# Two transformer blocks with self-attention, cross-attention and feed-forward, fp32

A Trainium2 kernel in raw Bass, and a series of changes to it. Each change is traced through the code, then its result is given.

`setup` loads the weights and builds the modulation tables and folded context weights; `layer` then runs once per block, writing `x_mid` and then `out`. Each layer makes 16 rounds of two sequences, with one `nc.Fori` loop per engine. TensorE does the products and transposes into four two-bank PSUM tensors `lin`, `sc`, `tr` and `tok`; ScalarE empties `lin` and computes exponentials, VectorE does statistics, maxima, rotation, normalising by the softmax sums and residuals, and GpSimd computes inverse roots and bias sums. Tensors in `arena` are carved at fixed offsets and reused every round. Within a layer, ordering between engines, and from a VectorE instruction to one that reads its result, comes from counted semaphores whose per-round targets come from `Count` or from expressions in `i`.

## The inputs

The reference program's inputs, by name, type and shape:

~~~text
x: float32 [32, 100, 256]
cond_1024: float32 [32, 256]
ctx_768: float32 [32, 361, 192]
L0_xcond_W_ada: float32 [256, 1536]
L0_xcond_b_ada: float32 [1536]
L0_xcond_W_qkv: float32 [256, 768]
L0_xcond_b_qkv: float32 [768]
L0_xcond_W_proj: float32 [256, 256]
L0_xcond_b_proj: float32 [256]
L0_xcond_W_ctx: float32 [192, 256]
L0_xcond_b_ctx: float32 [256]
L0_xcond_W_q: float32 [256, 256]
L0_xcond_W_k: float32 [256, 256]
L0_xcond_W_v: float32 [256, 256]
L0_xcond_W_out: float32 [256, 256]
L0_xcond_b_out: float32 [256]
L0_xcond_W_fc1: float32 [256, 1024]
L0_xcond_b_fc1: float32 [1024]
L0_xcond_W_fc2: float32 [1024, 256]
L0_xcond_b_fc2: float32 [256]
L1_xcond_ln1_w: float32 [256]
L1_xcond_ln1_b: float32 [256]
L1_xcond_g1_w: float32 [256, 256]
L1_xcond_g1_b: float32 [256]
L1_xcond_b1_w: float32 [256, 256]
L1_xcond_b1_b: float32 [256]
L1_xcond_ln2_w: float32 [256]
L1_xcond_ln2_b: float32 [256]
L1_xcond_g2_w: float32 [256, 256]
L1_xcond_g2_b: float32 [256]
L1_xcond_b2_w: float32 [256, 256]
L1_xcond_b2_b: float32 [256]
L1_xcond_sa_wq: float32 [256, 1024]
L1_xcond_sa_wkv: float32 [256, 2048]
L1_xcond_sa_wo: float32 [1024, 256]
L1_xcond_sa_bo: float32 [256]
L1_xcond_ca_lnc_w: float32 [192]
L1_xcond_ca_lnc_b: float32 [192]
L1_xcond_ca_wq: float32 [256, 1024]
L1_xcond_ca_wkv: float32 [192, 2048]
L1_xcond_ca_wo: float32 [1024, 256]
L1_xcond_ca_bo: float32 [256]
L1_xcond_ff_w1: float32 [256, 1024]
L1_xcond_ff_b1: float32 [1024]
L1_xcond_ff_w2: float32 [1024, 256]
L1_xcond_ff_b2: float32 [256]
~~~

## The kernel

This version passes the check below.

~~~python
from contextlib import ExitStack
import numpy as np
import concourse.bass as bass
from concourse import mybir
F32 = mybir.dt.float32
ALU = mybir.AluOpType
ACT = mybir.ActivationFunctionType
AX_X = mybir.AxisListType.X
P = 128
B, N, D = 32, 100, 256
M, DC = 361, 192
H = 16
FF = 4 * D
PAIR = 2
ROUNDS = B // PAIR
T = PAIR * N
C = D // P
CF = FF // P
KC = 96
CC = DC // KC
MP = 121
MCH = [(m, min(MP, M - m)) for m in range(0, M, MP)]
NM = len(MCH)
HD = [D // H, 64]
WIDTH = [H * d for d in HD]
CW = [w // P for w in WIDTH]
EPS = [1e-6, 1e-5]
SCALE = [d ** -0.5 for d in HD]
SELF_HEADS = 4
BANK = 512
HEADS_OF = {"self": SELF_HEADS, "cross": 1}
KEYS_OF = {"self": N, "cross": M}
GROUPS_OF = {k: PAIR * H // n for k, n in HEADS_OF.items()}
GROUPS = sum(GROUPS_OF.values())
TOK_PARTS = [1, 2]
TOK_JOBS = [PAIR * (2 * parts + 3) for parts in TOK_PARTS]
NORMS = [3, 4]
ROT = 4
ROTATIONS = 3 * CW[1] // ROT + PAIR * CW[1] // 2
SWAP = [(p + 16) % 32 for p in range(32)]
VECTOR_MARKS = [3 * 4 + 2 * PAIR * TOK_PARTS[0],
                3 * 4 + 3 * PAIR * NM + 2 * PAIR * TOK_PARTS[1] + 3 * ROTATIONS]
COLS = [("b_ada", 12), ("b_qkv", 6), ("b_ctx", 2), ("b_fc1_0", 8), ("b_fc1_1", 8), ("ln_w", 4), ("ln_b", 4),
        ("g_b", 4), ("beta_b", 4), ("lnc_w", 2), ("lnc_b", 2), ("mask", 8)]
ROWS = 6
def lin_order(L):
    cw, banks = CW[L], TOK_PARTS[L]
    ctx_k = [("ctx_k", PAIR * cw)]
    ctx_t = [("ctx_t", PAIR * CC)]
    sorts = (ctx_k if L == 0 else []) + [("t0", C), ("q", cw), ("k", cw), ("v", PAIR * banks)]
    sorts += (ctx_t + ctx_k if L == 1 else []) + [("ctx_v0", NM * banks), ("ctx_v1", NM * banks)]
    sorts += [("o1", PAIR * banks), ("t1", C), ("q2", cw), ("o2", PAIR * banks), ("t2", C), ("f1", CF)]
    first, n = {}, 0
    for name, count in sorts:
        first[name] = n
        n += count
    assert n % 2 == 0
    return first, n
class Count:
    def __init__(self, i, per, start=0):
        self.i, self.per, self.start, self.n = i, per, start, 0
    def at(self, n):
        return self.i * self.per + (self.start + n)
    def next(self):
        self.n += 1
        return self.at(self.n)
    def end(self):
        assert self.n == self.per, (self.n, self.per)
def group_heads(kind, g):
    if kind == "cross":
        return g // H, [g % H]
    b, q = divmod(g, H // SELF_HEADS)
    first = q // 2 * 2 * SELF_HEADS + q % 2
    return b, list(range(first, first + 2 * SELF_HEADS, 2))
def spread(ap, shape):
    return ap.rearrange("p (m o) -> p m o", o=1).broadcast_to(shape)
def two_blocks(nc, a, out):
    with ExitStack() as ctx:
        def sb(name, shape):
            return ctx.enter_context(nc.sbuf_tensor(name, list(shape), F32))
        def sem(name):
            return ctx.enter_context(nc.semaphore(name))
        lin, sc, tr, tok = (ctx.enter_context(nc.psum_tensor(n, [P, 2, BANK], F32)) for n in ("lin", "sc", "tr", "tok"))
        w1 = {n: sb("w1_" + n, a["w1_" + n].shape) for n in ("q", "k", "v", "o", "cq", "ck", "cv", "co", "f1", "f2")}
        cols = sb("cols_sb", [P, sum(n for _, n in COLS)])
        ident, rows = sb("ident_sb", [P, P]), sb("rows_sb", [N, ROWS, D])
        cos, sin = sb("cos_sb", [P, M]), sb("sin_sb", [P, M])
        mods = [sb("mod0", [P, 12, B]), sb("mod1", [P, 8, B])]
        modcur = sb("modcur", [P, 12, PAIR])
        derived = sb("derived", [P, 3, C])
        half = sb("half", [P, 2 * NM])
        norm = {n: sb(n, s) for n, s in (("stats", [P, 6, 6]), ("mv", [P, 6, 2]), ("veps", [P, 6]), ("rstd", [P, 6]))}
        soft = {n: sb(n, [N, PAIR, H]) for n in ("negmax", "sums", "rinv")}
        arena = sb("arena", [P, ARENA])
        used = [0]
        def carve(p, *shape):
            n = int(np.prod(shape))
            ap = arena[0:p, used[0]:used[0] + n]
            used[0] += n
            assert used[0] <= ARENA, used[0]
            dims = "abcd"[:len(shape)]
            if len(shape) > 1:
                ap = ap.rearrange(f"p ({' '.join(dims)}) -> p {' '.join(dims)}", **dict(zip(dims, shape)))
            return ap
        at, pos = {}, 0
        for name, n in COLS:
            at[name] = cols[:, pos:pos + n]
            pos += n
        at["bq"], at["b_ck"], at["b_cv"] = derived[:, 0], derived[:, 1], derived[:, 2]
        x_mid = nc.dram_tensor("x_mid", [B, N, D], F32, kind="Internal").ap()
        w1_loaded = sem("w1_loaded")
        w0 = {n: carve(P, *a["w0_" + n].shape[1:]) for n in ("qkv", "o", "cq", "co", "f1", "f2")}
        w0["ck"], w0["cv"] = carve(KC, CC, D), carve(KC, CC, D)
        layer0_start = used[0]
        setup(nc, sem, carve, a, at, w0, w1, cols, ident, rows, cos, sin, mods, derived, half, lin, sc, tr, w1_loaded)
        used[0] = layer0_start
        layer(nc, 0, sem, carve, a, at, w0, a["x"], x_mid, ident, rows, mods[0], modcur, half, norm, soft,
              lin, sc, tr, tok, cos, sin, w1_loaded)
        used[0] = 0
        layer(nc, 1, sem, carve, a, at, w1, x_mid, out, ident, rows, mods[1], modcur, half, norm, soft,
              lin, sc, tr, tok, cos, sin, w1_loaded)
ARENA = 28900
def setup(nc, sem, carve, a, at, w0, w1, cols, ident, rows, cos, sin, mods, derived, half, lin, sc, tr, w1_loaded):
    wada, wmod = carve(P, C, 12 * P), carve(P, 4, C, D)
    wctxT, wk, wv = carve(P, C, DC), carve(P, C, D), carve(P, C, D)
    condT, silu_c, gain = carve(P, C, B), carve(P, C, B), carve(P, 2, C, B)
    vectors_loaded, factors_loaded, rest_loaded = sem("vectors_loaded"), sem("factors_loaded"), sem("rest_loaded")
    silu_done, folded_out = sem("silu_done"), sem("folded_out")
    mod0_ready, mod1_ready, fold_ready, bias_ready = (sem(n) for n in ("mod0_ready", "mod1_ready", "fold_ready", "bias_ready"))
    step = sem("setup_step")
    with nc.Block() as block:
        @block.sync
        def _(sp):
            sp.dma_start(condT, a["condT"]).then_inc(vectors_loaded, 16)
            sp.dma_start(cols[:], a["cols"]).then_inc(vectors_loaded, 16)
            for dst, name in ((wada, "wada"), (wmod, "wmod"), (wctxT, "wctxT"), (wk, "w0_k"), (wv, "w0_v")):
                sp.dma_start(dst, a[name]).then_inc(factors_loaded, 16)
            loads = [(w0[n], a["w0_" + n]) for n in ("qkv", "o", "cq", "co", "f1", "f2")]
            loads += [(ident[:], a["ident"]), (cos[:], a["cos"]), (sin[:], a["sin"]),
                      (rows[:], a["rows"].partition_broadcast(N))]
            for dst, src in loads:
                sp.dma_start(dst, src).then_inc(rest_loaded, 16)
            for name, dst in w1.items():
                sp.dma_start(dst[:], a["w1_" + name]).then_inc(w1_loaded, 16)
            sp.wait_ge(rest_loaded, 16 * len(loads))
        @block.scalar
        def _(act):
            act.wait_ge(vectors_loaded, 32)
            nc.scalar.activation(silu_c, condT, ACT.Silu).then_inc(silu_done, 1)
            act.wait_ge(fold_ready, 1)
            for bank, dst in enumerate((w0["ck"], w0["cv"])):
                nc.scalar.copy(dst, sc[0:KC, bank, 0:CC * D].rearrange("p (c n) -> p c n", c=CC)).then_inc(folded_out, 1)
            act.wait_ge(folded_out, 2)
        @block.tensor
        def _(pe):
            pe.wait_ge(silu_done, 1)
            pe.wait_ge(factors_loaded, 80)
            for m in range(12):
                for c in range(C):
                    mm = nc.tensor.matmul(lin[:, 0, m * B:(m + 1) * B], wada[:, c, m * P:(m + 1) * P],
                                          silu_c[:, c, :], start=(c == 0), stop=(c == C - 1))
            mm.then_inc(mod0_ready, 1)
            for k in range(4):
                for m in range(C):
                    o = (k * C + m) * B
                    for c in range(C):
                        mm = nc.tensor.matmul(lin[:, 1, o:o + B], wmod[:, k, c, m * P:(m + 1) * P],
                                              condT[:, c, :], start=(c == 0), stop=(c == C - 1))
            mm.then_inc(mod1_ready, 1)
            for bank, w in enumerate((wk, wv)):
                for r in range(CC):
                    for c in range(C):
                        mm = nc.tensor.matmul(sc[0:KC, bank, r * D:(r + 1) * D], wctxT[:, c, r * KC:(r + 1) * KC],
                                              w[:, c, :], start=(c == 0), stop=(c == C - 1))
            mm.then_inc(fold_ready, 1)
            for j, w in enumerate((wk, wv)):
                for m in range(C):
                    for c in range(C):
                        mm = nc.tensor.matmul(tr[:, 0, C * j + m:C * j + m + 1], w[:, c, m * P:(m + 1) * P],
                                              at["b_ctx"][:, c:c + 1], start=(c == 0), stop=(c == C - 1))
            mm.then_inc(bias_ready, 1)
        @block.vector
        def _(dve):
            done = [0]
            def then_wait(ins):
                done[0] += 1
                ins.then_inc(step, 1)
                dve.wait_ge(step, done[0])
            then_wait(nc.vector.memset(half[:], -0.5))
            dve.wait_ge(vectors_loaded, 32)
            then_wait(nc.vector.tensor_scalar(derived[:, 0], at["b_qkv"][:, 0:C], SCALE[0], None, ALU.mult))
            dve.wait_ge(mod0_ready, 1)
            then_wait(nc.vector.tensor_tensor(mods[0][:], lin[:, 0, 0:12 * B].rearrange("p (m b) -> p m b", b=B),
                                              spread(at["b_ada"], [P, 12, B]), ALU.add))
            for s in range(3):
                scale = mods[0][:, 4 * s + C:4 * s + 2 * C, :]
                then_wait(nc.vector.tensor_scalar(scale, scale, 1.0, None, ALU.add))
            dve.wait_ge(mod1_ready, 1)
            for k in range(2):
                g, beta = (lin[:, 1, j * C * B:(j + 1) * C * B].rearrange("p (m b) -> p m b", b=B) for j in (2 * k, 2 * k + 1))
                of = {n: spread(at[n][:, k * C:(k + 1) * C], [P, C, B]) for n in ("g_b", "ln_w", "ln_b", "beta_b")}
                shift, scale = mods[1][:, 4 * k:4 * k + C, :], mods[1][:, 4 * k + C:4 * k + 2 * C, :]
                then_wait(nc.vector.tensor_tensor(gain[:, 0], g, of["g_b"], ALU.add))
                then_wait(nc.vector.tensor_scalar(gain[:, 0], gain[:, 0], 1.0, None, ALU.add))
                then_wait(nc.vector.tensor_tensor(scale, gain[:, 0], of["ln_w"], ALU.mult))
                then_wait(nc.vector.tensor_tensor(gain[:, 1], gain[:, 0], of["ln_b"], ALU.mult))
                then_wait(nc.vector.tensor_tensor(shift, beta, gain[:, 1], ALU.add))
                then_wait(nc.vector.tensor_tensor(shift, shift, of["beta_b"], ALU.add))
            dve.wait_ge(bias_ready, 1)
            then_wait(nc.vector.tensor_copy(derived[:, 1:3], tr[:, 0, 0:2 * C].rearrange("p (j c) -> p j c", c=C)))
def layer(nc, L, sem_of, carve, a, at, w, x_src, x_dst, ident, rows, mod, modcur, half, norm, soft,
          lin, sc, tr, tok, cos, sin, w1_loaded):
    hd, cw, width, parts = HD[L], CW[L], WIDTH[L], TOK_PARTS[L]
    stats, mv, veps, rstd = (norm[n] for n in ("stats", "mv", "veps", "rstd"))
    negmax, sums, rinv = (soft[n] for n in ("negmax", "sums", "rinv"))
    J, LIN = lin_order(L)
    TOK = TOK_JOBS[L]
    QS = cw if L == 0 else cw // ROT
    QREADY = 2 * cw if L == 0 else ROTATIONS
    part_heads = H // parts
    part_cols = width // parts
    part_chunks = cw // parts
    w_q = w["qkv"][:, :, 0:D] if L == 0 else w["q"]
    w_k = w["qkv"][:, :, D:2 * D] if L == 0 else w["k"]
    w_v = w["qkv"][:, :, 2 * D:3 * D] if L == 0 else w["v"]
    row = 3 * L
    def sem(name):
        return sem_of(f"{name}_{L}")
    x_in = carve(N, PAIR, D)
    x_now = carve(N, PAIR, D)
    x_bias = carve(N, PAIR, D)
    xn = carve(N, PAIR, D)
    hT = carve(P, C, T)
    qT, kT = carve(P, cw, T), carve(P, cw, T)
    v_self = carve(N, PAIR, width)
    kc = carve(P, PAIR, cw, M)
    vc = carve(MP, PAIR, NM, width)
    ctxT = carve(KC, PAIR, CC, M)
    prob = carve(N, 2, 400)
    probT = carve(MP, 2, 400)
    o_tok = carve(N, PAIR, width)
    oT = carve(P, cw, T)
    if L == 0:
        qmask = carve(P, cw, P // hd, T)
        gT = carve(P, CF, T)
    else:
        gT = qT
        ctx_in = carve(MP, PAIR * NM, DC)
        swapped = carve(P, ROT * T)
    x_loaded, ctx_loaded, x_stored = sem("x_loaded"), sem("ctx_loaded"), sem("x_stored")
    x_in_free, ctx_free = sem("x_in_free"), sem("ctx_free")
    lin_ready, lin_out = sem("lin_ready"), sem("lin_out")
    tok_ready, tok_out = sem("tok_ready"), sem("tok_out")
    sc_ready, max_ready, prob_ready = sem("sc_ready"), sem("max_ready"), sem("prob_ready")
    tr_ready, probT_ready = sem("tr_ready"), sem("probT_ready")
    var_ready, rstd_ready, xn_ready = sem("var_ready"), sem("rstd_ready"), sem("xn_ready")
    bias_added, mod_ready = sem("bias_added"), sem("mod_ready")
    q_ready = sem("q_ready")
    cleared, step, stats_seen = sem("cleared"), sem("vector_step"), sem("stats_seen")
    ctx_dmas = PAIR if L == 0 else 2 * PAIR
    with nc.Block() as block:
        @block.sync
        def _(sp):
            if L == 1:
                sp.wait_ge(w1_loaded, 16 * len(w))
                sp.wait_ge(cleared, 1)
            with nc.Fori(0, ROUNDS, engines=[sp.engine]) as i:
                sp.wait_ge(ctx_free, i + 1)
                for b in range(PAIR):
                    if L == 0:
                        sp.dma_start(ctxT[:, b], a["ctxT"][bass.ds(i * PAIR + b, 1)].rearrange("o p c m -> (o p) c m"))\
                          .then_inc(ctx_loaded, 16)
                    else:
                        src = a["ctx"][bass.ds(i * PAIR + b, 1)].rearrange("o m d -> (o m) d")
                        whole, rest = MCH[-1]
                        sp.dma_start(ctx_in[:, b * NM:b * NM + NM - 1, :],
                                     src[0:whole].rearrange("(t p) d -> p t d", p=MP)).then_inc(ctx_loaded, 16)
                        sp.dma_start(ctx_in[0:rest, b * NM + NM - 1, :], src[whole:M]).then_inc(ctx_loaded, 16)
                sp.wait_ge(x_in_free, i + 1)
                sp.dma_start(x_in, x_src[bass.ds(i * PAIR, PAIR)].rearrange("b n d -> n b d")).then_inc(x_loaded, 16)
                sp.wait_ge(tok_out, i * TOK + (2 + TOK))
                sp.dma_start(x_dst[bass.ds(i * PAIR, PAIR)].rearrange("b n d -> n b d"), x_now).then_inc(x_stored, 16)
            sp.wait_ge(x_stored, 16 * ROUNDS)
        @block.gpsimd
        def _(pool):
            pool.sem_inc(x_in_free, 1)
            pool.sem_inc(ctx_free, 1)
            with nc.Fori(0, ROUNDS, engines=[pool.engine]) as i:
                roots = Count(i, NORMS[L])
                pool.wait_ge(lin_out, i * LIN + 2)
                n_mod = mod.shape[1]
                nc.gpsimd.tensor_copy(modcur[:, 0:n_mod, :], mod[:, :, bass.ds(i * PAIR, PAIR)]).then_inc(mod_ready, 1)
                def inverse_root(p, n):
                    pool.wait_ge(var_ready, roots.next())
                    nc.gpsimd.tensor_tensor(rstd[0:p, 0:n], veps[0:p, 0:n], half[0:p, 0:n], ALU.pow).then_inc(rstd_ready, 1)
                def add_bias(src, r):
                    nc.gpsimd.tensor_tensor(x_bias, src, rows[:, r:r + 1, :].broadcast_to([N, PAIR, D]), ALU.add)\
                      .then_inc(bias_added, 1)
                inverse_root(N, PAIR)
                pool.wait_ge(tok_out, i * TOK + 2)
                pool.wait_ge(x_loaded, i * 16 + 16)
                add_bias(x_in, row)
                pool.wait_ge(xn_ready, i * 6 + 2)
                pool.wait_ge(bias_added, i * 3 + 1)
                pool.sem_inc(x_in_free, 1)
                if L == 1:
                    inverse_root(MP, PAIR * NM)
                for stage in (1, 2):
                    inverse_root(N, PAIR)
                    add_bias(x_now, row + stage)
                roots.end()
        @block.scalar
        def _(act):
            act.sem_inc(lin_out, 2)
            with nc.Fori(0, ROUNDS, engines=[act.engine]) as i:
                filled = Count(i, LIN)
                maxima = Count(i, GROUPS)
                def filled_bank():
                    n = filled.n
                    act.wait_ge(lin_ready, filled.next())
                    return lin[:, n % 2]
                def evict_modulated(stage):
                    s = 2 * C * (stage if L == 0 else stage // 2)
                    for c in range(C):
                        ps = filled_bank()
                        if stage == 0 and c == 0:
                            act.wait_ge(mod_ready, i + 1)
                        for b in range(PAIR):
                            ins = nc.scalar.activation(hT[:, c, b * N:(b + 1) * N], ps[:, b * N:(b + 1) * N], ACT.Identity,
                                                       bias=modcur[:, s + c, b:b + 1], scale=modcur[:, s + C + c, b:b + 1])
                        ins.then_inc(lin_out, 1)
                def evict_chunks(dst, n, scale, bias=None):
                    for c in range(cw):
                        ps = filled_bank()
                        if bias is None:
                            nc.scalar.activation(dst[:, c, :], ps[:, 0:n], ACT.Copy, scale=scale).then_inc(lin_out, 1)
                        else:
                            nc.scalar.activation(dst[:, c, :], ps[:, 0:n], ACT.Identity, scale=scale,
                                                 bias=bias[:, c:c + 1]).then_inc(lin_out, 1)
                def evict_context_keys():
                    for b in range(PAIR):
                        evict_chunks(kc[:, b], M, 1.0, at["b_ck"] if L == 0 else None)
                def evict_context_values(b):
                    for t, (_, mn) in enumerate(MCH):
                        for h in range(parts):
                            ps = filled_bank()
                            nc.scalar.copy(vc[0:mn, b, t, h * part_cols:(h + 1) * part_cols], ps[0:mn, 0:part_cols])\
                              .then_inc(lin_out, 1)
                def probabilities(kind):
                    keys = KEYS_OF[kind]
                    for g in range(GROUPS_OF[kind]):
                        n = maxima.n
                        b, hs = group_heads(kind, g)
                        act.wait_ge(max_ready, maxima.next())
                        for k, h in enumerate(hs):
                            ins = nc.scalar.activation(prob[:, n % 2, k * keys:(k + 1) * keys],
                                                       sc[0:N, n % 2, k * keys:(k + 1) * keys], ACT.Exp,
                                                       bias=negmax[:, b, h:h + 1], accum_out=sums[:, b, h:h + 1])
                        ins.then_inc(prob_ready, 1)
                def evict_attention(bias):
                    for b in range(PAIR):
                        for h in range(parts):
                            ps = filled_bank()[:, 0:part_chunks * N].rearrange("p (c n) -> p c n", n=N)
                            dst = oT[:, h * part_chunks:(h + 1) * part_chunks, b * N:(b + 1) * N]
                            if bias is None:
                                ins = nc.scalar.copy(dst, ps)
                            else:
                                for c in range(part_chunks):
                                    ins = nc.scalar.activation(dst[:, c], ps[:, c], ACT.Identity, bias=bias[:, c:c + 1])
                            ins.then_inc(lin_out, 1)
                if L == 0:
                    evict_context_keys()
                evict_modulated(0)
                evict_chunks(qT, T, SCALE[L], at["bq"] if L == 0 else None)
                evict_chunks(kT, T, 1.0, at["b_qkv"][:, C:2 * C] if L == 0 else None)
                for b in range(PAIR):
                    for h in range(parts):
                        ps = filled_bank()
                        nc.scalar.copy(v_self[:, b, h * part_cols:(h + 1) * part_cols], ps[0:N, 0:part_cols])\
                          .then_inc(lin_out, 1)
                if L == 1:
                    for b in range(PAIR):
                        for c in range(CC):
                            ps = filled_bank()
                            nc.scalar.activation(ctxT[:, b, c, :], ps[0:KC, 0:M], ACT.Identity,
                                                 bias=at["lnc_b"][0:KC, c:c + 1],
                                                 scale=at["lnc_w"][0:KC, c:c + 1]).then_inc(lin_out, 1)
                    evict_context_keys()
                evict_context_values(0)
                evict_context_values(1)
                probabilities("self")
                evict_attention(at["b_qkv"][:, 2 * C:3 * C] if L == 0 else None)
                evict_modulated(1)
                evict_chunks(qT, T, SCALE[L])
                probabilities("cross")
                evict_attention(at["b_cv"] if L == 0 else None)
                evict_modulated(2)
                for m in range(CF):
                    ps = filled_bank()
                    nc.scalar.activation(gT[:, m, :], ps[:, 0:T], ACT.Gelu_apprx_tanh if L == 0 else ACT.Gelu,
                                         bias=at[f"b_fc1_{L}"][:, m:m + 1]).then_inc(lin_out, 1)
                filled.end()
                maxima.end()
        @block.vector
        def _(dve):
            if L == 1:
                nc.vector.memset(ctx_in, 0.0)
            nc.vector.memset(tr[:], 0.0).then_inc(cleared, 1)
            dve.sem_inc(tok_out, 2)
            with nc.Fori(0, ROUNDS, engines=[dve.engine]) as i:
                marks = Count(i, VECTOR_MARKS[L])
                toks = Count(i, TOK)
                groups = Count(i, GROUPS)
                roots = Count(i, NORMS[L])
                rows_done = Count(i, 6)
                chunks = Count(i, QREADY)
                def mark(ins):
                    ins.then_inc(step, 1)
                    return marks.next()
                def normalise(src, dst, p, n, done):
                    first = [mark(nc.vector.bn_stats(stats[0:p, s, :], src[:, s])) for s in range(n)]
                    dve.wait_ge(step, first[-1])
                    dve.sem_inc(stats_seen, 1)
                    for s in range(n):
                        last = mark(nc.vector.bn_aggr(mv[0:p, s, :], stats[0:p, s, :]))
                    dve.wait_ge(step, last)
                    nc.vector.tensor_scalar(veps[0:p, 0:n], mv[0:p, 0:n, 1], EPS[L], None, ALU.add).then_inc(var_ready, 1)
                    dve.wait_ge(rstd_ready, roots.next())
                    for s in range(n):
                        done(nc.vector.tensor_scalar(dst[:, s], src[:, s], mv[0:p, s, 0:1], rstd[0:p, s:s + 1],
                                                     ALU.subtract, ALU.mult))
                def normalise_rows(src):
                    def done(ins):
                        ins.then_inc(xn_ready, 1)
                        rows_done.next()
                    normalise(src, xn, N, PAIR, done)
                def mask_queries(name):
                    for c in range(cw):
                        dve.wait_ge(lin_out, i * LIN + (2 + J[name] + c + 1))
                        nc.vector.tensor_tensor(qmask[:, c], qT[:, c:c + 1, :].broadcast_to([P, P // hd, T]),
                                                spread(at["mask"], [P, P // hd, T]), ALU.mult).then_inc(q_ready, 1)
                        chunks.next()
                def rotate(buf, last_job, reps, n):
                    def runs(ap):
                        return ap.rearrange("p (r n) -> p r n", n=n)
                    def table(t):
                        return t[:, 0:n].unsqueeze(1).broadcast_to([P, reps, n])
                    sw = swapped[:, 0:reps * n]
                    dve.wait_ge(lin_out, i * LIN + (2 + last_job + 1))
                    by_sin = mark(nc.vector.tensor_tensor(runs(sw), runs(buf), table(sin), ALU.mult))
                    dve.wait_ge(step, by_sin)
                    mark(nc.vector.tensor_tensor(runs(buf), runs(buf), table(cos), ALU.mult))
                    shuffled = mark(nc.vector.stream_shuffle(sw, sw, SWAP))
                    dve.wait_ge(step, shuffled)
                    nc.vector.tensor_tensor(buf, buf, sw, ALU.add).then_inc(q_ready, 1)
                    dve.wait_ge(q_ready, chunks.next())
                def rotate_tokens(dst, name):
                    for c in range(0, cw, ROT):
                        rotate(dst[:, c:c + ROT, :].rearrange("p c t -> p (c t)"), J[name] + c + ROT - 1, ROT * PAIR, N)
                def attend(kind):
                    heads, keys, total = HEADS_OF[kind], KEYS_OF[kind], GROUPS_OF[kind]
                    g0 = groups.n
                    part_groups = part_heads // heads
                    for s in range(total + 3):
                        if s < total:
                            n = g0 + s
                            b, hs = group_heads(kind, s)
                            dve.wait_ge(sc_ready, groups.next())
                            nc.vector.tensor_reduce(negmax[:, b, hs[0]:hs[-1] + 1:2],
                                                    sc[0:N, n % 2, 0:heads * keys].rearrange("p (h k) -> p h k", h=heads),
                                                    AX_X, ALU.max, negate=True).then_inc(max_ready, 1)
                        if 1 <= s <= total:
                            n = g0 + s - 1
                            p, used = (N, heads * N) if kind == "self" else (MP, NM * N)
                            dve.wait_ge(tr_ready, groups.at(n + 1))
                            nc.vector.tensor_copy(probT[0:p, n % 2, 0:used], tr[0:p, n % 2, 0:used]).then_inc(probT_ready, 1)
                        if s >= 3 and (s - 2) % part_groups == 0:
                            b, part = divmod((s - 2) // part_groups - 1, parts)
                            hs = slice(part * part_heads, (part + 1) * part_heads)
                            bank = toks.n % 2
                            dve.wait_ge(tok_ready, toks.next())
                            inverted = mark(nc.vector.reciprocal(rinv[:, b, hs], sums[:, b, hs]))
                            dve.wait_ge(step, inverted)
                            nc.vector.tensor_tensor(
                                o_tok[:, b, part * part_cols:(part + 1) * part_cols].rearrange("p (h d) -> p h d", d=hd),
                                tok[0:N, bank, 0:part_cols].rearrange("p (h d) -> p h d", d=hd),
                                spread(rinv[:, b, hs], [N, part_heads, hd]), ALU.mult).then_inc(tok_out, 1)
                def add_residual(stage):
                    dve.wait_ge(bias_added, i * 3 + (stage + 1))
                    if stage == 0:
                        dve.wait_ge(x_stored, i * 16)
                    for b in range(PAIR):
                        bank = toks.n % 2
                        dve.wait_ge(tok_ready, toks.next())
                        nc.vector.tensor_tensor(x_now[:, b], tok[0:N, bank, 0:D], x_bias[:, b], ALU.add).then_inc(tok_out, 1)
                    dve.wait_ge(tok_out, toks.at(toks.n + 2))
                dve.wait_ge(x_loaded, i * 16 + 16)
                normalise_rows(x_in)
                if L == 0:
                    mask_queries("q")
                else:
                    dve.wait_ge(ctx_loaded, i * (16 * ctx_dmas) + 16 * ctx_dmas)
                    normalise(ctx_in, ctx_in, MP, PAIR * NM, mark)
                    rotate_tokens(qT, "q")
                    rotate_tokens(kT, "k")
                    for b in range(PAIR):
                        for c in range(0, cw, 2):
                            rotate(kc[:, b, c:c + 2, :].rearrange("p c t -> p (c t)"), J["ctx_k"] + b * cw + c + 1, 2, M)
                attend("self")
                add_residual(0)
                normalise_rows(x_now)
                if L == 0:
                    mask_queries("q2")
                else:
                    rotate_tokens(qT, "q2")
                attend("cross")
                add_residual(1)
                normalise_rows(x_now)
                add_residual(2)
                for count in (marks, toks, groups, roots, rows_done, chunks):
                    count.end()
        @block.tensor
        def _(pe):
            if L == 1:
                pe.wait_ge(w1_loaded, 16 * len(w))
            pe.wait_ge(cleared, 1)
            with nc.Fori(0, ROUNDS, engines=[pe.engine], hint_back_edge=True) as i:
                jobs = Count(i, LIN)
                toks = Count(i, TOK)
                groups = Count(i, GROUPS)
                def free_lin():
                    n = jobs.n
                    pe.wait_ge(lin_out, jobs.next())
                    return lin[:, n % 2]
                def free_tok():
                    n = toks.n
                    pe.wait_ge(tok_out, toks.next())
                    return tok[:, n % 2]
                def evicted(name, count):
                    pe.wait_ge(lin_out, i * LIN + (2 + J[name] + count))
                def normalised_to_features(stage):
                    for c in range(C):
                        ps = free_lin()
                        for b in range(PAIR):
                            if c == 0:
                                pe.wait_ge(xn_ready, i * 6 + (PAIR * stage + b + 1))
                            mm = nc.tensor.transpose(ps[:, b * N:(b + 1) * N], xn[:, b, c * P:(c + 1) * P], ident[0:N, 0:N])
                        mm.then_inc(lin_ready, 1)
                def project(wt, m, src, n, chunks):
                    ps = free_lin()
                    for c in range(chunks):
                        mm = nc.tensor.matmul(ps[:, 0:n], wt[:, c, m * P:(m + 1) * P], src[:, c, :],
                                              start=(c == 0), stop=(c == chunks - 1))
                    mm.then_inc(lin_ready, 1)
                def context_keys():
                    for b in range(PAIR):
                        if L == 1:
                            evicted("ctx_t", (b + 1) * CC)
                        for m in range(cw):
                            project(w["ck"], m, ctxT[:, b], M, CC)
                def context_values(b):
                    for m0, mn in MCH:
                        for h in range(parts):
                            ps = free_lin()
                            for c in range(CC):
                                mm = nc.tensor.matmul(ps[0:mn, 0:part_cols], ctxT[:, b, c, m0:m0 + mn],
                                                      w["cv"][:, c, h * part_cols:(h + 1) * part_cols],
                                                      start=(c == 0), stop=(c == CC - 1))
                            mm.then_inc(lin_ready, 1)
                def head_scores(kind, out_ps, b, h):
                    tokens = slice(b * N, (b + 1) * N)
                    if L == 0:
                        c, j = divmod(h, P // hd)
                        q, r = qmask[:, c, j, tokens], slice(0, P)
                    else:
                        c, r = h * hd // P, slice(h * hd % P, h * hd % P + hd)
                        q = qT[r, c, tokens]
                    k = kT[r, c, tokens] if kind == "self" else kc[r, b, c, :]
                    return nc.tensor.matmul(out_ps, q, k, start=True, stop=True)
                def attend(kind):
                    heads, keys, total = HEADS_OF[kind], KEYS_OF[kind], GROUPS_OF[kind]
                    g0 = groups.n
                    part_groups = part_heads // heads
                    for s in range(total + 2):
                        if s < total:
                            n = g0 + s
                            b, hs = group_heads(kind, s)
                            for k, h in enumerate(hs):
                                mm = head_scores(kind, sc[0:N, n % 2, k * keys:(k + 1) * keys], b, h)
                            mm.then_inc(sc_ready, 1)
                            groups.next()
                        if 1 <= s <= total:
                            n = g0 + s - 1
                            pe.wait_ge(prob_ready, groups.at(n + 1))
                            if kind == "self":
                                tiles = [(k * N, N) for k in range(heads)]
                            else:
                                tiles = MCH
                            for t, (m0, mn) in enumerate(tiles):
                                mm = nc.tensor.transpose(tr[0:mn, n % 2, t * N:(t + 1) * N], prob[:, n % 2, m0:m0 + mn],
                                                         ident[0:N, 0:N])
                            mm.then_inc(tr_ready, 1)
                        if s >= 2:
                            g = s - 2
                            n = g0 + g
                            b, hs = group_heads(kind, g)
                            if g % part_groups == 0:
                                ps = free_tok()
                            pe.wait_ge(probT_ready, groups.at(n + 1))
                            for k, h in enumerate(hs):
                                o = h % part_heads * hd
                                f = slice(h * hd, (h + 1) * hd)
                                if kind == "self":
                                    mm = nc.tensor.matmul(ps[0:N, o:o + hd], probT[0:N, n % 2, k * N:(k + 1) * N],
                                                          v_self[:, b, f], start=True, stop=True)
                                else:
                                    for t, (_, mn) in enumerate(MCH):
                                        mm = nc.tensor.matmul(ps[0:N, o:o + hd], probT[0:mn, n % 2, t * N:(t + 1) * N],
                                                              vc[0:mn, b, t, f], start=(t == 0), stop=(t == NM - 1))
                            if (g + 1) % part_groups == 0:
                                mm.then_inc(tok_ready, 1)
                def attention_to_features():
                    before = toks.n - PAIR * parts
                    for b in range(PAIR):
                        for h in range(parts):
                            ps = free_lin()
                            pe.wait_ge(tok_out, toks.at(2 + before + b * parts + h + 1))
                            for c in range(part_chunks):
                                f = (h * part_chunks + c) * P
                                mm = nc.tensor.transpose(ps[:, c * N:(c + 1) * N], o_tok[:, b, f:f + P], ident[0:N, 0:N])
                            mm.then_inc(lin_ready, 1)
                def to_rows(name, per_seq, src, wt, chunks):
                    for b in range(PAIR):
                        ps = free_tok()
                        evicted(name, (b + 1) * per_seq if per_seq else CF)
                        for c in range(chunks):
                            mm = nc.tensor.matmul(ps[0:N, 0:D], src[:, c, b * N:(b + 1) * N], wt[:, c, :],
                                                  start=(c == 0), stop=(c == chunks - 1))
                        mm.then_inc(tok_ready, 1)
                if L == 0:
                    pe.wait_ge(ctx_loaded, i * (16 * ctx_dmas) + 16 * ctx_dmas)
                    context_keys()
                normalised_to_features(0)
                evicted("t0", C)
                for wt in (w_q, w_k):
                    for m in range(cw):
                        project(wt, m, hT, T, C)
                for b in range(PAIR):
                    for h in range(parts):
                        ps = free_lin()
                        for c in range(C):
                            mm = nc.tensor.matmul(ps[0:N, 0:part_cols], hT[:, c, b * N:(b + 1) * N],
                                                  w_v[:, c, h * part_cols:(h + 1) * part_cols],
                                                  start=(c == 0), stop=(c == C - 1))
                        mm.then_inc(lin_ready, 1)
                if L == 1:
                    pe.wait_ge(step, i * VECTOR_MARKS[1] + CTX_MARKS)
                    for b in range(PAIR):
                        for c in range(CC):
                            ps = free_lin()
                            for t, (m0, mn) in enumerate(MCH):
                                mm = nc.tensor.transpose(ps[0:KC, m0:m0 + mn], ctx_in[0:mn, b * NM + t, c * KC:(c + 1) * KC],
                                                         ident[0:mn, 0:mn])
                            mm.then_inc(lin_ready, 1)
                    context_keys()
                    pe.sem_inc(ctx_free, 1)
                context_values(0)
                context_values(1)
                if L == 0:
                    evicted("ctx_v1", NM * parts)
                    pe.sem_inc(ctx_free, 1)
                evicted("v", PAIR * parts)
                pe.wait_ge(q_ready, i * QREADY + (QS if L == 0 else QREADY - QS))
                attend("self")
                attention_to_features()
                to_rows("o1", parts, oT, w["o"], cw)
                normalised_to_features(1)
                evicted("t1", C)
                for m in range(cw):
                    project(w["cq"], m, hT, T, C)
                pe.wait_ge(q_ready, i * QREADY + QREADY)
                evicted("ctx_v1", NM * parts)
                attend("cross")
                attention_to_features()
                to_rows("o2", parts, oT, w["co"], cw)
                normalised_to_features(2)
                evicted("t2", C)
                for m in range(CF):
                    project(w["f1"], m, hT, T, C)
                to_rows("f1", 0, gT, w["f2"], CF)
                for count in (jobs, toks, groups):
                    count.end()
CTX_MARKS = 4 + 2 * PAIR * NM + PAIR * NM
def chunked(w, p=P):
    return np.ascontiguousarray(w.reshape(-1, p, w.shape[1]).transpose(1, 0, 2))
def rotary_columns(w):
    return w.reshape(w.shape[0], H, 2, 16, 2).transpose(0, 1, 2, 4, 3).reshape(w.shape)
def feature_columns(v, p=P):
    v = v.reshape(-1, p).T
    return np.concatenate([v, np.zeros((P - p, v.shape[1]), v.dtype)]) if p < P else v
def rotary_tables():
    freq = (np.float32(1.0) / np.float32(10000.0) ** (np.arange(0, 64, 2, dtype=np.float32) / np.float32(64))).astype(np.float32)
    angle = np.arange(M, dtype=np.float32)[:, None] * freq[None, :]
    row = np.arange(P)
    f = 16 * (row % 64 // 32) + row % 16
    sign = np.where(row % 32 < 16, 1.0, -1.0).astype(np.float32)[:, None]
    return np.cos(angle)[:, f].T.astype(np.float32), (np.sin(angle)[:, f].T * sign).astype(np.float32)
def kernel(**inputs):
    import concourse.bacc as bacc
    from concourse.bass_utils import run_bass_kernel_spmd
    v = {k: np.asarray(x) for k, x in inputs.items()}
    l0 = {k[9:]: x for k, x in v.items() if k.startswith("L0_xcond_")}
    l1 = {k[9:]: x for k, x in v.items() if k.startswith("L1_xcond_")}
    cos, sin = rotary_tables()
    mask = np.kron(np.eye(P // HD[0], dtype=np.float32), np.ones((HD[0], 1), np.float32))
    vectors = {
        "b_ada": [l0["b_ada"]], "b_qkv": [l0["b_qkv"]], "b_ctx": [l0["b_ctx"]], "b_fc1_0": [l0["b_fc1"]],
        "b_fc1_1": [l1["ff_b1"]], "ln_w": [l1["ln1_w"], l1["ln2_w"]], "ln_b": [l1["ln1_b"], l1["ln2_b"]],
        "g_b": [l1["g1_b"], l1["g2_b"]], "beta_b": [l1["b1_b"], l1["b2_b"]],
    }
    cols = [feature_columns(x) for name, _ in COLS[:9] for x in vectors[name]]
    cols += [feature_columns(l1["ca_lnc_w"], KC), feature_columns(l1["ca_lnc_b"], KC), mask]
    arrays = {
        "x": v["x"], "ctx": v["ctx_768"],
        "ctxT": v["ctx_768"].reshape(B, M, CC, KC).transpose(0, 3, 2, 1),
        "condT": chunked(v["cond_1024"].T), "cols": np.concatenate(cols, axis=1),
        "rows": np.stack([l0["b_proj"], l0["b_out"], l0["b_fc2"], l1["sa_bo"], l1["ca_bo"], l1["ff_b2"]]),
        "ident": np.eye(P, dtype=np.float32), "cos": cos, "sin": sin,
        "wada": chunked(l0["W_ada"]),
        "wmod": np.stack([chunked(l1[n]) for n in ("g1_w", "b1_w", "g2_w", "b2_w")], axis=1),
        "wctxT": chunked(l0["W_ctx"].T), "w0_k": chunked(l0["W_k"]), "w0_v": chunked(l0["W_v"]),
        "w0_qkv": chunked(l0["W_qkv"]), "w0_o": chunked(l0["W_proj"]), "w0_cq": chunked(l0["W_q"]),
        "w0_co": chunked(l0["W_out"]), "w0_f1": chunked(l0["W_fc1"]), "w0_f2": chunked(l0["W_fc2"]),
        "w1_q": chunked(rotary_columns(l1["sa_wq"])), "w1_k": chunked(rotary_columns(l1["sa_wkv"][:, :WIDTH[1]])),
        "w1_v": chunked(l1["sa_wkv"][:, WIDTH[1]:]), "w1_o": chunked(l1["sa_wo"]),
        "w1_cq": chunked(rotary_columns(l1["ca_wq"])), "w1_ck": chunked(rotary_columns(l1["ca_wkv"][:, :WIDTH[1]]), KC),
        "w1_cv": chunked(l1["ca_wkv"][:, WIDTH[1]:], KC), "w1_co": chunked(l1["ca_wo"]),
        "w1_f1": chunked(l1["ff_w1"]), "w1_f2": chunked(l1["ff_w2"]),
    }
    nc = bacc.Bacc("TRN2", target_bir_lowering=False, num_devices=1)
    args = {}
    for name in arrays:
        arrays[name] = np.ascontiguousarray(arrays[name])
        args[name] = nc.dram_tensor("in_" + name, arrays[name].shape, F32, kind="ExternalInput").ap()
    out = nc.dram_tensor("out", [B, N, D], F32, kind="ExternalOutput").ap()
    two_blocks(nc, args, out)
    return run_bass_kernel_spmd(nc, [{"in_" + n: x for n, x in arrays.items()}], core_ids=[0]).results[0]["out"]
~~~

## The check

Each version is built for the chip and then run in the instruction-level simulator with its race detector on. The run must end, and the outputs must be finite and agree with the reference within bounds. A version can fail by a data race (a PSUM bank conflict among them), a semaphore race, a deadlock, NaN or inf, wrong values, a read of memory that it has not written, or a refusal by the build. The simulator fills memory that was never written with NaN and refuses most reads of bytes that still belong to an earlier tile.

## Change 1, to the kernel above

~~~diff
--- before.py
+++ after.py
@@ -256,7 +256,7 @@
     var_ready, rstd_ready, xn_ready = sem("var_ready"), sem("rstd_ready"), sem("xn_ready")
     bias_added, mod_ready = sem("bias_added"), sem("mod_ready")
     q_ready = sem("q_ready")
-    cleared, step, stats_seen = sem("cleared"), sem("vector_step"), sem("stats_seen")
+    cleared, step = sem("cleared"), sem("vector_step")
     ctx_dmas = PAIR if L == 0 else 2 * PAIR
     with nc.Block() as block:
         @block.sync
@@ -419,9 +419,8 @@
                     return marks.next()
                 def normalise(src, dst, p, n, done):
                     first = [mark(nc.vector.bn_stats(stats[0:p, s, :], src[:, s])) for s in range(n)]
-                    dve.wait_ge(step, first[-1])
-                    dve.sem_inc(stats_seen, 1)
                     for s in range(n):
+                        dve.wait_ge(step, first[s])
                         last = mark(nc.vector.bn_aggr(mv[0:p, s, :], stats[0:p, s, :]))
                     dve.wait_ge(step, last)
                     nc.vector.tensor_scalar(veps[0:p, 0:n], mv[0:p, 0:n, 1], EPS[L], None, ALU.add).then_inc(var_ready, 1)
@@ -447,11 +446,11 @@
                         return t[:, 0:n].unsqueeze(1).broadcast_to([P, reps, n])
                     sw = swapped[:, 0:reps * n]
                     dve.wait_ge(lin_out, i * LIN + (2 + last_job + 1))
-                    by_sin = mark(nc.vector.tensor_tensor(runs(sw), runs(buf), table(sin), ALU.mult))
+                    shuffled = mark(nc.vector.stream_shuffle(sw, buf, SWAP))
+                    dve.wait_ge(step, shuffled)
+                    by_cos = mark(nc.vector.tensor_tensor(runs(buf), runs(buf), table(cos), ALU.mult))
+                    by_sin = mark(nc.vector.tensor_tensor(runs(sw), runs(sw), table(sin), ALU.mult))
                     dve.wait_ge(step, by_sin)
-                    mark(nc.vector.tensor_tensor(runs(buf), runs(buf), table(cos), ALU.mult))
-                    shuffled = mark(nc.vector.stream_shuffle(sw, sw, SWAP))
-                    dve.wait_ge(step, shuffled)
                     nc.vector.tensor_tensor(buf, buf, sw, ALU.add).then_inc(q_ready, 1)
                     dve.wait_ge(q_ready, chunks.next())
                 def rotate_tokens(dst, name):
@@ -703,7 +702,7 @@
     angle = np.arange(M, dtype=np.float32)[:, None] * freq[None, :]
     row = np.arange(P)
     f = 16 * (row % 64 // 32) + row % 16
-    sign = np.where(row % 32 < 16, 1.0, -1.0).astype(np.float32)[:, None]
+    sign = np.where(row % 32 < 16, -1.0, 1.0).astype(np.float32)[:, None]
     return np.cos(angle)[:, f].T.astype(np.float32), (np.sin(angle)[:, f].T * sign).astype(np.float32)
 def kernel(**inputs):
     import concourse.bacc as bacc
~~~

The change drops `stats_seen`, gives each `bn_aggr` its own wait on `step`, makes `rotate` shuffle before multiplying by `sin`, and swaps the values of `sign`. Two things are to be checked: whether each `sin` row's sign suits the row already moved into `swapped`, and whether the waits on `step` order every dependent access to `stats`, `mv`, `buf` and `sw`.

`stream_shuffle(sw, buf, SWAP)` now runs first, so low rows of `sw` hold the pair's high feature and high rows hold the low one. Each is then multiplied by the `sin` of the row where it already stands: -1 on low rows, 1 on high rows. The sum gives lo·cos - hi·sin and hi·cos + lo·sin, exactly the products of the kernel above. The angle index `f` uses `row % 16`, so both rows of a pair share it.

In `rotate`, the wait for `shuffled` puts the read of `buf` before its in-place `cos` product and the write of `sw` before the `sin` product. Those two touch different buffers, and `by_sin` is one count above `by_cos`, so that wait covers both before the final add. `q_ready` is waited on before the next call reuses `sw`. The marks stay at three per rotation.

In `normalise`, `first[s]` counts the first `s + 1` `bn_stats`. The Trainium skill's page "PSUM — Partial Sum Buffer" calls VectorE's queue strict FIFO with increments on completion, so `stats[0:p, s, :]` is written. The wait for `last` then covers every `bn_aggr` before `mv` is read, and the previous call's readers of `mv` stand in the queue ahead of slot 0's `bn_stats`, so they are finished before the first `bn_aggr`.

Verdict: it passes the check.

Result: the version passed the check.

## Change 2, to the kernel above

~~~diff
--- before.py
+++ after.py
@@ -419,9 +419,8 @@
                     return marks.next()
                 def normalise(src, dst, p, n, done):
                     first = [mark(nc.vector.bn_stats(stats[0:p, s, :], src[:, s])) for s in range(n)]
-                    dve.wait_ge(step, first[-1])
-                    dve.sem_inc(stats_seen, 1)
                     for s in range(n):
+                        dve.wait_ge(step, first[s])
                         last = mark(nc.vector.bn_aggr(mv[0:p, s, :], stats[0:p, s, :]))
                     dve.wait_ge(step, last)
                     nc.vector.tensor_scalar(veps[0:p, 0:n], mv[0:p, 0:n, 1], EPS[L], None, ALU.add).then_inc(var_ready, 1)
~~~

In `normalise`, one wait for the last `bn_stats` and an increment of `stats_seen` give way to a wait on `first[s]` before each `bn_aggr`. Two things are to be checked: whether reaching `first[s]` on `step` means that `stats[0:p, s, :]` has been written, and whether earlier readers of `mv` have finished when the first `bn_aggr` overwrites it.

Each `bn_stats` passes through `mark`, which increments `step` and returns its running count, so `first` holds `n` consecutive counts. The Trainium skill's page "PSUM — Partial Sum Buffer" states that VectorE's queue is strict FIFO and that an increment attached to an engine instruction fires on its completion. When `step` reaches `first[s]`, the `bn_stats` for slots 0 to `s` are complete, and `bn_aggr` for slot `s` reads only `stats[0:p, s, :]`. The wait for `last` still covers all `n` results. `mark` is called as often as before, so `VECTOR_MARKS` and `CTX_MARKS` hold, and no wait names `stats_seen`.

`mv` has two kinds of reader. The `veps` instruction is finished once VectorE passes `rstd_ready`, since GpSimd raises that only after `var_ready`. The subtract-multiply instructions come closest to a new `bn_aggr` in layer 1, where `normalise(ctx_in, ...)` directly follows `normalise_rows(x_in)`. They stand in the queue ahead of the new `bn_stats` for slot 0, and the first `bn_aggr` waits for that one's completion. The other calls are separated by `xn_ready` or `step`, TensorE's work and VectorE's waits for `tok_ready` in `add_residual`.

Verdict: it passes the check.

Result: the version passed the check.

## Change 3, on top of change 1

This one passes the check and is taken as given; later changes start from it.

~~~diff
--- before.py
+++ after.py
@@ -499,6 +499,8 @@
                     mask_queries("q")
                 else:
                     dve.wait_ge(ctx_loaded, i * (16 * ctx_dmas) + 16 * ctx_dmas)
+                    if True:
+                        dve.wait_ge(cleared, 1)
                     normalise(ctx_in, ctx_in, MP, PAIR * NM, mark)
                     rotate_tokens(qT, "q")
                     rotate_tokens(kT, "k")
~~~

## Change 4, on top of change 3

~~~diff
--- before.py
+++ after.py
@@ -463,9 +463,9 @@
                     for s in range(total + 3):
                         if s < total:
                             n = g0 + s
-                            b, hs = group_heads(kind, s)
+                            b, h = divmod(s * heads, H)
                             dve.wait_ge(sc_ready, groups.next())
-                            nc.vector.tensor_reduce(negmax[:, b, hs[0]:hs[-1] + 1:2],
+                            nc.vector.tensor_reduce(negmax[:, b, h:h + heads],
                                                     sc[0:N, n % 2, 0:heads * keys].rearrange("p (h k) -> p h k", h=heads),
                                                     AX_X, ALU.max, negate=True).then_inc(max_ready, 1)
                         if 1 <= s <= total:
~~~

In the vector engine's `attend`, the group maximum now goes to the contiguous columns `h:h + heads` of `negmax`, with `b` and `h` from `divmod(s * heads, H)`. Two things are to be checked: whether those columns are the ones that `probabilities` reads as `bias` for the same group, and whether no write to `negmax` overlaps columns that the scalar engine may still be reading.

For self-attention `group_heads` gives group 0 heads 0, 2, 4, 6 and group 1 heads 1, 3, 5, 7, and `sc` holds each group's heads in that order. The reduce now puts group 0's maxima in `negmax` columns 0:4 and group 1's in 4:8. `probabilities` still reads `bias=negmax[:, b, h:h + 1]` with `h` from `group_heads`, so for group 0 it reads columns 0, 2, 4 and 6. Columns 4 and 6 are not the ones that group 0's `max_ready` covers.

For the overlap, the reduce of group 1 waits only for `sc_ready` at 2. TensorE raises that at `s` 1 after the group's scores into the other `sc` bank, and only afterwards executes `pe.wait_ge(prob_ready, groups.at(n + 1))` for group 0. VectorE's write of columns 4:8 thus has no order against ScalarE's group 0 exponential for head 4, which reads column 4. With even and odd columns the two groups were disjoint.

This is a data race in the first self-attention of layer 0. The misplaced maxima are a second fault: in round 0 group 0's exponentials can read columns 4 and 6 before any write. The race detector judges the write when it occurs, while values are compared after the run.

Verdict: it fails with a data race.

Result: the version failed with a data race.

~~~text
RaceCondition: Single-core race (core 0)
WRITE(negmax) without proper synchronization with prior op READ(negmax) which is Activation instruction #26, but this WRITE is only synchronized with Activation instructions through #23.
Prior Instruction I-398 : ACT Activation out=[dt.float32@arena_set+16576:[[28900, 100], [1, 100]], dt.float32@sums_set+4:[[32, 100], [1, 1]]] in=[dt.float32@sc_set+200:[[1024, 100], [1, 100]], dt.float32@negmax_set+4:[[32, 100], [1, 1]], 1, 0] func=ActivationFunctionType.Exp 
Current Instruction I-713 : DVE TensorReduce wait:S[sc_ready_0]>=R[DVE_tmp_710] out=[dt.float32@negmax_set+4:[[32, 100], [1, 4]]] in=[dt.float32@sc_set+512:[[1024, 100], [100, 4], [1, 100]]] op=AluOpType.max axis=AxisListType.X negate=True  update:S[max_ready_0]++1
~~~
